# A change to a kernel

A Trainium2 kernel in raw Bass. Each change is traced through the code before it is run; then its result is given, and at the end why.

## The inputs

From the reference program:

~~~python
kernel_name = 'mk_gnn_resnorm_d2_gnn_r8_74b7f2'
~~~

The reference program's inputs, by name, type and shape:

~~~text
x: float32 [12500, 128]
src: int32 [400000]
dst: int32 [400000]
edge_attr_64: float32 [400000, 64]
L0_gnn_W1: float32 [128, 192]
L0_gnn_b1: float32 [128]
L0_gnn_W2: float32 [128, 128]
L0_gnn_b2: float32 [128]
L0_gnn_Wih: float32 [384, 128]
L0_gnn_bih: float32 [384]
L0_gnn_Whh: float32 [384, 128]
L0_gnn_bhh: float32 [384]
L1_gnn_weight: float32 [128, 128]
L1_gnn_root_weight: float32 [128, 128]
L1_gnn_bias: float32 [128]
~~~

## The kernel

This version passes the check below. Parts that the changes do not touch are left out, as marked.

~~~python
from contextlib import ExitStack
import concourse.bass as bass
from concourse import mybir
fp32 = mybir.dt.float32
fp16 = mybir.dt.float16
fp8 = mybir.dt.float8e3
int32 = mybir.dt.int32
ALU = mybir.AluOpType
ACT = mybir.ActivationFunctionType
AX = mybir.AxisListType
NODES, EDGES, D, DE = 12500, 400000, 128, 64
P = 128
TILES = EDGES // P
BT = 5
BLOCKS = TILES // BT
BE = BT * P
SEGW = 32
GN = 4
# ... lines 19 to 22 left out
NP = CH * LO
GP = NP // GN
W = NP // P
GR = P // GN
# ... lines 27 to 36 left out
SCALE = 2048.0
WB = 7
# ... lines 39 to 42 left out
EPS = 1e-5
# ... lines 44 to 47 left out
HEAD = 2
# ... lines 49 to 52 left out
C, LOS = 49, 256
# ... lines 54 to 56 left out
GB = 10
PAIRS = GB // 2
PH = 32
PT = 5
PN = PT * P
OPEN = 36
ITER = 18
# ... lines 64 to 69 left out
RING = 7
# ... lines 71 to 76 left out
class Place:
# ... lines 78 to 84 left out
    def sem(self, name):
        sem = self.ctx.enter_context(self.nc.semaphore(self.prefix + name))
# ... lines 87 to 92 left out
def reach(eng, sem, value):
    if not isinstance(value, int) or value > 0:
        eng.wait_ge(sem, value)
# ... lines 96 to 114 left out
def prologue(nc, h):
# ... lines 116 to 127 left out
    with ExitStack() as ctx:
# ... lines 129 to 134 left out
        c1, lo = dst4[:].bitcast(fp32), src4[:].bitcast(fp32)
# ... lines 136 to 145 left out
        before, less, prev = m.sb("before", [C, LOS]), m.sb("less", [C, LOS]), m.sb("prev", [C, 1])
        first = m.sb("first", [C, P])
# ... lines 148 to 172 left out
        hi_ready, c1_ready, lo_int, lo_ready = m.sem("hi_ready"), m.sem("c1_ready"), m.sem("lo_int"), m.sem("lo_ready")
# ... lines 174 to 181 left out
        made, kept, sums, moved, own_step = m.sem("made"), m.sem("kept"), m.sem("sums"), m.sem("moved"), m.sem("own_step")
# ... lines 183 to 237 left out
        def _(act):
# ... lines 239 to 249 left out
            def e_copy(n):
# ... lines 251 to 254 left out
                tiles = pair_tiles(n)
# ... lines 256 to 338 left out
        def _(dve):
# ... lines 340 to 438 left out
            def folded_weights():
# ... lines 440 to 449 left out
                V.tensor_tensor(h.root1[:], h.root[:], h.ident[:], ALU.add).then_inc(kept, 1)
                V.tensor_tensor(h.wext[:, 0:D], h.weight[:], w127[:], ALU.subtract).then_inc(kept, 1)
# ... lines 452 to 475 left out
        def _(pe):
# ... lines 477 to 503 left out
            def rows_before():
                pe.wait_ge(scan, 3)
                nc.tensor.matmul(psm[0:C, LOS:LOS + 1], upper[:], cum[:, LOS - 1:LOS], start=True, stop=True).then_inc(prev_ready, 1)
            def turn_first():
                pe.wait_ge(scan, 7)
                nc.tensor.transpose(psm[:, 384:384 + C], first[:], h.ident[0:C, 0:C]).then_inc(turned, 1)
# ... lines 510 to 560 left out
class Phase:
    def __init__(self, i, p, tiles=PT, col=0):
        self.i, self.p, self.tiles, self.col = i, p, tiles, col
    def n(self, per, plus=0):
        return self.i * per + (self.p * per + plus)
YR = 5
# ... lines 567 to 577 stand in the diff
    for c in range(OPEN):
        body(Step(0, c))
    for c in range(OPEN, BLOCKS):
        p, k = divmod(c - OPEN, PH)
        body(Step(0, c), k, Phase(0, p))
def stream(nc, h):
    with ExitStack() as ctx:
        m = Place(nc, ctx, "stream")
        acc = m.sb("acc", [P, ACC])
        sums = m.sb("sums", [D, NP])
# ... lines 588 to 593 left out
        col1 = [m.sb(f"col1{k}", [P, GB, LOS], fp16) for k in range(2)]
        a_sb = [m.sb(f"a_sb{k}", [P, PAIRS, 2 * LOS], fp8) for k in range(AR)]
        xt, xq = m.sb("xt", [D, PN]), m.sb("xq", [P, PT, D])
        deg2 = m.sb("deg2", [2, PN])
        rz, nn = m.sb("rz", [P, PT, 2 * D]), m.sb("nn", [P, PT, D])
        df, vb = m.sb("df", [P, PT, D]), m.sb("vb", [P, PT, D])
        st, mv = m.sb("st", [P, PT, 6]), m.sb("mv", [P, PT, 2])
        var, std, rstd = m.sb("var", [P, PT]), m.sb("std", [P, PT]), m.sb("rstd", [P, PT])
        tt = xb = m.sb("xb", [P, PT, D])
        xtb, rb = m.sb("xtb", [D, PT, P]), m.sb("rb", [P, PT, D])
        z = [m.sb("z0", [P, PT, 2, D], fp16), m.sb("z1", [P, 3, 2, D], fp16)]
        strip = [m.sb(f"strip{k}", [P, PT, LOS], fp8) for k in range(RING)]
        late = [m.sb(f"late{k}", [P, 3, LOS], fp8) for k in range(RING)]
# ... lines 607 to 614 left out
        pse2 = m.ps("pse", 1024)
        pse = [pse2[:, 512 * k:512 * (k + 1)] for k in range(2)]
        psa4 = m.ps("psa", 2048)
        psa = [psa4[:, 512 * k:512 * (k + 1)] for k in range(3)]
        psw = [m.ps(f"psw{k}") for k in range(2)]
        ramp_bank = psa4[:, 1536:2048]
# ... lines 621 to 626 stand in the diff
        idx_in, ea_in, a_stored = h.idx_in, h.ea_in, m.sems("a_stored", AR)
        e_done, sum_done, relu_done = m.sem("e_done"), m.sem("sum_done"), m.sem("relu_done")
        seg1_ready, agg_done = m.sem("seg1_ready"), m.sem("agg_done")
        twin_ready, hot_ready, a_done, a_out = m.sem("twin_ready"), m.sem("hot_ready"), m.sem("a_done"), m.sem("a_out")
        ea_ready, cleared, rolled = m.sem("ea_ready"), m.sem("cleared"), m.sem("rolled")
        xt_in, deg_in, ones_set = m.sem("xt_in"), m.sem("deg_in"), m.sem("ones_set")
        xq_turned, xq_ready, g_done, rz_ready = m.sem("xq_turned"), m.sem("xq_ready"), m.sem("g_done"), m.sem("rz_ready")
        rh_done, t_ready, n_ready, mix = m.sem("rh_done"), m.sem("t_ready"), m.sem("n_ready"), m.sem("mix")
        v_done, stats, var_ready, std_ready = m.sem("v_done"), m.sem("stats"), m.sem("var_ready"), m.sem("std_ready")
        rstd_ready, xb_ready, hi_ready, z_ready = m.sem("rstd_ready"), m.sem("xb_ready"), m.sem("hi_ready"), m.sem("z_ready")
        x_turned, xtb_ready, r_done, r_ready = m.sem("x_turned"), m.sem("xtb_ready"), m.sem("r_done"), m.sem("r_ready")
        r_stored, strip_in, late_in = m.sem("r_stored"), m.sems("strip_in", RING), m.sems("late_in", RING)
        strip_done, strip_added, ramp_set = m.sem("strip_done"), m.sem("strip_added"), m.sem("ramp_set")
# ... lines 640 to 645 left out
        LAST = [Phase(0, ITER), Phase(0, ITER + 1, 3, PN)]
# ... lines 647 to 652 left out
        def _(sp):
# ... lines 654 to 660 left out
            def load_phase(ph):
                n = ph.tiles * P
                sp.wait_ge(g_done, ph.n(PT, 1))
                sp.dma_start(xt[:, 0:n], h.xT[:, bass.ds(ph.n(PN), n)]).then_inc(xt_in, 16)
                sp.dma_start(deg2[0:1, 0:n], h.deg[:, bass.ds(ph.n(PN), n)]).then_inc(deg_in, 16)
            def load_strip(ph, c, to, arrived):
                n, at = ph.tiles * (P // 2), ph.n(PN // 2)
                for e in range(2):
                    sp.dma_start(to[e::2, 0:ph.tiles, :].bitcast(fp16),
                                 h.A[at // AG][e * C + c:e * C + c + 1, at % AG * LH:(at % AG + n) * LH].rearrange("a (t g l) -> (a g) t l", g=64, l=LH)
                                 ).then_inc(arrived, 16)
            def store_r(ph):
                n = ph.tiles * P
                sp.wait_ge(r_ready, ph.n(1, 1))
                sp.dma_start(h.r[bass.ds(ph.n(PN), n), :].rearrange("(t p) f -> p t f", p=P), rb[:, 0:ph.tiles]).then_inc(r_stored, 16)
            def body(s, k=None, ph=None):
                if k == 0:
                    load_phase(ph)
                if s.c % (PH // 2) == 8 and s.c > PH // 2:
                    load_idx(s.back(-8), min(PH // 2, BLOCKS - s.c - 8))
# ... lines 681 to 697 stand in the diff
                            reach(sp, strip_done, ph.n(C))
# ... lines 699 to 723 stand in the diff
                if s.c < AHEAD:
                    return
                if s.c % (PH // 2) == 0:
                    pool.wait_ge(idx_in[s.c // (PH // 2) % 2], s.turn(PH, 16))
                reach(pool, relu_done, s.times(1, 1 - YR))
                reach(pool, e_done, s.times(2, -6))
                for t in range(BT):
                    nc.gpsimd.indirect_dma_start(
                        out=yg[s.c % YR][:, t, :], out_offset=None, in_=h.y,
                        in_offset=bass.IndirectOffsetOnAxis(ap=idx[s.c // (PH // 2) % 2][:, s.c % (PH // 2), t:t + 1], axis=0)
                    ).then_inc(gathered[s.c % YR], 16)
            block_loop(pool, body)
# ... lines 736 to 746 stand in the diff
        def _(act):
            def store_a(s):
                act.wait_ge(a_out, s.times(PAIRS, PAIRS))
# ... lines 750 to 755 left out
            def gate_work(k, ph):
                T = ph.tiles
                if k == 2:
                    act.wait_ge(xq_turned, ph.n(1, 1))
                    for lo in range(0, T, 4):
# ... lines 761 to 773 stand in the diff
                act.wait_ge(x_turned, ph.n(1, 1))
                for lo in range(0, T, 4):
# ... lines 776 to 794 stand in the diff
                for j in range(PAIRS):
                    act.wait_ge(a_done, s.times(PAIRS, j + 1))
                    nc.scalar.copy(a_sb[s.c % AR][0:RW, j, :], psa[BANK[j]][0:RW, :], saturate=False).then_inc(a_out, 1)
                    if j == 1 and s.c >= 1:
                        store_a(s.back(1))
                    if j == 1 and k is not None:
                        early_gate_work(k, ph)
                    if j == 3:
                        relu(s)
                if k is not None:
                    gate_work(k, ph)
# ... lines 806 to 814 stand in the diff
                n = len(strips_in(q))
                nc.scalar.copy(degs[:, 4 * q:4 * q + 2 * n].rearrange("p (c e) -> p c e", e=2),
                               made[:, 2 * (q % 2):2 * (q % 2) + n, D:2 * D + 2:D + 1]).then_inc(degs_kept, 1)
            def deviation(q):
                n = sub(q)
                act.wait_ge(fstats, 8 * q + 2 * n)
                nc.scalar.activation(fstd[q % 2][:, 0:n], fmv[q % 2][:, 0:n, 1], ACT.Sqrt, bias=tiny[:, 0:1]).then_inc(fstd_ready, 1)
            def norm(q):
# ... lines 823 to 825 left out
                for x in range(sub(q)):
                    nc.scalar.activation(pair[q % 2][:, x, :], oo[q % 2][:, x, :], ACT.Identity, bias=fmid[q % 2][:, x:x + 1],
                                         scale=frstd[q % 2][:, x:x + 1]).then_inc(out_ready, 1)
# ... lines 829 to 844 left out
            for x in range(AR):
                act.wait_ge(a_stored[x], 16 * uses(x, BLOCKS))
        @block.vector
        def _(dve):
# ... lines 849 to 854 left out
            def add_segment(s, at):
                dve.wait_ge(e_done, s.times(2, 4 if s.c < BLOCKS - 1 else 3))
                reach(dve, agg_done, s.times(1))
                V.tensor_tensor(acc[:, bass.ds(at, SEGW)], acc[:, bass.ds(at, SEGW)], pse[1][:, 2 * D:2 * D + SEGW],
                                ALU.add).then_inc(agg_done, 1)
            def add_gathered(s, half):
                lo, hi = ((0, 3), (3, BT))[half]
# ... lines 862 to 864 left out
                V.tensor_tensor(yg[s.c % YR][:, lo:hi, :], pse[half][:, 0:(hi - lo) * D].rearrange("p (t d) -> p t d", d=D),
                                yg[s.c % YR][:, lo:hi, :], ALU.add).then_inc(sum_done, 1)
# ... lines 867 to 870 left out
            def twin_of(s, kind, lo, hi, n):
                return twin[s.c % 2][:, kind, lo:hi, :].unsqueeze(2).broadcast_to([P, hi - lo, n // 2, 2])
            def paired(n, groups):
                return ramp[:, 0:n].rearrange("p (a b) -> p a b", b=2).unsqueeze(1).broadcast_to([P, groups, n // 2, 2])
            def rows(s):
                dve.wait_ge(twin_ready, s.times(1, 1))
                reach(dve, a_done, s.times(PAIRS, -PAIRS))
                V.tensor_tensor(row1[s.c % 2][:].rearrange("p g (a b) -> p g a b", b=2), paired(RW, GB),
                                twin_of(s, 0, 0, GB, RW), ALU.is_equal)
            def cols(s, half):
                lo, hi = ((0, 6), (6, GB))[half]
                V.tensor_tensor(col1[s.c % 2][:, lo:hi, :].rearrange("p g (a b) -> p g a b", b=2), paired(LOS, hi - lo),
                                twin_of(s, 1, lo, hi, LOS), ALU.is_equal).then_inc(hot_ready, 1)
# ... lines 884 to 886 left out
                                tall(ramp[:, 0:SEGW], BT), ALU.is_equal).then_inc(seg1_ready, 1)
            def add_strip(ph, c):
# ... lines 889 to 932 stand in the diff
                V.scalar_tensor_tensor(zz[:, 0:T, 1, 0:D - 1], xb[:, 0:T, 0:D - 1], SCALE, zz[:, 0:T, 0, 0:D - 1], ALU.mult,
                                       ALU.subtract).then_inc(z_ready, 1)
            def root_sum(ph):
                T = ph.tiles
                dve.wait_ge(r_done, ph.n(1, 1))
# ... lines 938 to 944 stand in the diff
                dve.wait_ge(g_done, ph.n(PT, PT + 1))
                dve.wait_ge(agg_done, ph.n(PH, OPEN + PH - 1))
                V.tensor_copy(acc[:, 0:PN], acc[:, PN:2 * PN]).then_inc(rolled, 1)
                dve.wait_ge(rolled, ph.n(3, 1))
                V.tensor_copy(acc[:, PN:ACC - PN], acc[:, 2 * PN:ACC]).then_inc(rolled, 1)
                dve.wait_ge(rolled, ph.n(3, 2))
                V.memset(acc[:, ACC - PN:], 0.0).then_inc(rolled, 1)
                dve.wait_ge(rolled, ph.n(3, 3))
            def body(s, k=None, ph=None):
                if s.c >= 1:
                    x = (s.c - 4) % 4 if k is None else k % 8
                    if s.c < 4:
                        x = s.c - 1
                        if x == 0:
# ... lines 959 to 965 stand in the diff
                        if n in done:
# ... lines 967 to 974 stand in the diff
                if s.c < 4:
                    V.memset(sums[:, s.c * (NP // 4):(s.c + 1) * (NP // 4)], 0.0).then_inc(cleared, 1)
# ... lines 977 to 979 left out
                add_at(0)
                if more:
                    rows(nxt)
                add_at(1)
                if more:
                    cols(nxt, 0)
# ... lines 986 to 998 stand in the diff
            V.memset(acc[:], 0.0).then_inc(cleared, 1)
            for k in range(2):
# ... lines 1001 to 1008 left out
            V.memset(tiny[:], EPS).then_inc(ones_set, 1)
            V.tensor_copy(ramp_bank[:, 0:LOS // 2], h.iota_lo[:, 0:LOS].bitcast(fp32)).then_inc(ramp_set, 1)
# ... lines 1011 to 1013 left out
            for x in range(2):
                cols(Step(0, 0), x)
# ... lines 1016 to 1026 stand in the diff
                dve.wait_ge(degs_kept, q + 1)
                V.tensor_scalar(inv[q % 2][:, 0:sub(q)], degs[:, 4 * q:4 * q + sub(q)], 1.0, SCALE, ALU.max, ALU.mult).then_inc(inv_max, 1)
            def invert(q):
                dve.wait_ge(inv_max, q + 1)
                V.reciprocal(inv[q % 2][:, 0:sub(q)], inv[q % 2][:, 0:sub(q)]).then_inc(inv_ready, 1)
            def output(q):
# ... lines 1033 to 1035 left out
                for x in range(sub(q)):
                    V.scalar_tensor_tensor(oo[q % 2][:, x, :], made[:, 2 * (q % 2) + x // 2, x % 2 * (D + 1):x % 2 * (D + 1) + D],
                                           inv[q % 2][:, x:x + 1], rr[q % 3][:, x, :], ALU.mult, ALU.add).then_inc(o_ready, 1)
            def moments(q):
                for x in range(sub(q)):
                    dve.wait_ge(o_ready, 4 * q + x + 1)
                    V.bn_stats(fst[:, x, :], oo[q % 2][:, x, :]).then_inc(fstats, 1)
                for x in range(sub(q)):
                    dve.wait_ge(fstats, 8 * q + sub(q))
                    V.bn_aggr(fmv[q % 2][:, x, :], fst[:, x, :]).then_inc(fstats, 1)
            def spread(q):
                dve.wait_ge(fstd_ready, q + 1)
                reach(dve, out_ready, 4 * (q - 1))
                V.reciprocal(frstd[q % 2][:, 0:sub(q)], fstd[q % 2][:, 0:sub(q)]).then_inc(frstd_ready, 1)
            def middle(q):
                dve.wait_ge(frstd_ready, q + 1)
                V.scalar_tensor_tensor(fmid[q % 2][:, 0:sub(q)], fmv[q % 2][:, 0:sub(q), 0], -1.0, frstd[q % 2][:, 0:sub(q)], ALU.mult, ALU.mult
                                       ).then_inc(fmid_ready, 1)
            dve.wait_ge(cleared, 5)
            for q in range(QP + 2):
                if q < QP:
# ... lines 1057 to 1063 stand in the diff
                    spread(q - 2)
                if 1 <= q <= QP:
                    invert(q - 1)
# ... lines 1067 to 1071 left out
            V.tensor_reduce(degsum[:], degs[:], AX.X, ALU.add).then_inc(deg_summed, 1)
            dve.wait_ge(deg_total, 1)
            V.scalar_tensor_tensor(h.right[:], pse[0][0:1, 0:1], float(EDGES), h.right[:], ALU.is_equal, ALU.mult).then_inc(told, 1)
# ... lines 1075 to 1078 left out
        def _(pe):
# ... lines 1080 to 1088 left out
            def edge_product(s, half):
                lo, hi = ((0, 3), (3, BT))[half]
                reach(pe, sum_done, s.times(2, half - 1))
                for t in range(lo, hi):
                    last = nc.tensor.matmul(pse[half][:, (t - lo) * D:(t - lo + 1) * D], ea[s.c % 2][:, t * P:(t + 1) * P],
                                            h.w1b[:], start=True, stop=True)
                last.then_inc(e_done, 1)
            def counts(s, j):
                if j in (0, 3):
                    pe.wait_ge(hot_ready, s.times(2, 1 if j == 0 else 2))
                reach(pe, a_out, s.times(PAIRS, SPENT[j]))
                for e in range(2):
                    last = nc.tensor.matmul(psa[BANK[j]][0:RW, e * LOS:(e + 1) * LOS], row1[s.c % 2][:, 2 * j + e, :],
                                            col1[s.c % 2][:, 2 * j + e, :], start=True, stop=True)
                last.then_inc(a_done, 1)
            def accumulate(bank, zz, tiles, lo, hi, first=True, final=True):
                for n in range(lo, hi):
                    last = nc.tensor.matmul(bank[:, 0:LOS], zz[:, n // 2, n % 2, :], tiles[:, n // 2, :],
                                            start=(first and n == 0), stop=(final and n == hi - 1))
                return last
            def unit(ph, u):
# ... lines 1110 to 1115 stand in the diff
                        pe.wait_ge(strip_added, ph.n(C, c - 1))
                last = accumulate(psw[c % 2], z[0], strip[c % RING], PT * e, PT * (e + 1), True, e == 1)
                if e:
                    last.then_inc(strip_done, 1)
            def gate_work(k, ph):
# ... lines 1121 to 1138 stand in the diff
                    nc.tensor.matmul(w[:], deg2[:, t * P:(t + 1) * P], h.bias2[:], start=True, stop=False)
                    nc.tensor.matmul(w[:, 0:3 * D], acc[:, ph.col + t * P:ph.col + (t + 1) * P], h.wc[:], start=False, stop=False)
                    nc.tensor.matmul(w[:, D:], xt[:, t * P:(t + 1) * P], h.whh[:], start=False,
                                     stop=True).then_inc(g_done, 1)
                if k == 0 and ph.p and not ph.col:
                    reach(pe, strip_added, ph.n(C))
# ... lines 1145 to 1154 stand in the diff
                    last = nc.tensor.transpose(psw[t // 4][:, t % 4 * P:(t % 4 + 1) * P], xb[:, t, :], h.ident[:])
                last.then_inc(x_turned, 1)
# ... lines 1157 to 1167 stand in the diff
                pe.wait_ge(ea_in[s.c % 2], s.turn(2, 16))
                edge_product(s, 0)
                counts(s, 0)
                next_unit()
                counts(s, 1)
                next_unit()
# ... lines 1174 to 1176 left out
                edge_product(s, 1)
                next_unit()
                counts(s, 3)
# ... lines 1180 to 1185 stand in the diff
            pe.wait_ge(ea_ready, 4)
            pe.wait_ge(ones_set, 5)
            block_loop(pe, body)
            gate_work(2, LAST[1])
            def node_part(t):
                w = gate_bank(LAST[1], t)
# ... lines 1192 to 1199 stand in the diff
                node_part(t)
            pe.wait_ge(agg_done, BLOCKS)
# ... lines 1202 to 1229 stand in the diff
                                            h.wext[:], start=True, stop=True)
                last.then_inc(prod_done, 1)
            for c in range(C + 1):
# ... lines 1233 to 1239 stand in the diff
            nc.tensor.matmul(pse[0][0:1, 0:1], degsum[:], h.ones[:, 0:1], start=True, stop=True).then_inc(deg_total, 1)
def general(nc, h, layer):
    with ExitStack() as ctx:
# ... lines 1243 to 1252 left out
        pse = m.ps("pse", 1024)
# ... lines 1254 to 1289 left out
        def _(act):
            with unsorted(act):
                with act.Fori(0, BLOCKS) as b:
                    act.wait_ge(e_done, b + 1) if layer == 0 else act.wait_ge(gathered, (b + 1) * (16 * BT))
                    nc.scalar.activation(hid[:], pse[:, 0:BE].rearrange("p (t d) -> p t d", d=D) if layer == 0
                                         else got[:], ACT.Copy if layer else ACT.Relu).then_inc(hid_ready, 1)
# ... lines 1296 to 1298 left out
        def _(dve):
            V = nc.vector
            with unsorted(dve):
# ... lines 1302 to 1309 left out
                with dve.Fori(0, BLOCKS) as b:
# ... lines 1311 to 1314 left out
                    with dve.Fori(0, CH // 2) as pair:
                        for k in range(2):
# ... lines 1317 to 1319 left out
                            V.tensor_scalar(key[1 - k][:], key[k][:], -float(LO), None,
                                            ALU.add).then_inc(key_ready, 1)
                            dve.wait_ge(summed, b * CH + pair * 2 + (k + 1))
                            at = bass.ds(pair * (2 * LO) + k * LO, LO)
                            V.tensor_tensor(h.agg[:, at], h.agg[:, at], psf[:, 0:LO], ALU.add).then_inc(added, 1)
                            V.tensor_tensor(dsum[:, at], dsum[:, at], psg[:, 0:LO], ALU.add).then_inc(added, 1)
# ... lines 1326 to 1367 left out
def recover(nc, h):
    BC = WB * P
    with ExitStack() as ctx:
        m = Place(nc, ctx, "recover")
        xt = [m.sb(f"gxt{k}", [D, BC]) for k in range(2)]
        xq = [m.sb(f"gxq{k}", [P, WB, D]) for k in range(2)]
        deg2 = [m.sb(f"deg2{k}", [2, BC]) for k in range(2)]
        ag = [m.sb(f"ag{k}", [D, WB, P]) for k in range(2)]
        rz = [m.sb(f"rz{k}", [P, WB, 2 * D]) for k in range(2)]
        tt = [m.sb(f"tt{k}", [P, WB, D]) for k in range(2)]
        nn = [m.sb(f"nn{k}", [P, WB, D]) for k in range(2)]
        df = m.sb("df", [P, WB, D])
        vb = [m.sb(f"vb{k}", [P, WB, D]) for k in range(2)]
        st, mvb = m.sb("st", [P, WB, 6]), m.sb("mvb", [P, WB, 2])
# ... lines 1382 to 1384 left out
        ones_set, ag_ready, g_done, rz_ready = m.sem("ones_set"), m.sem("ag_ready"), m.sem("g_done"), m.sem("rz_ready")
        rh_done, t_ready, n_ready = m.sem("rh_done"), m.sem("t_ready"), m.sem("n_ready")
        mix, v_done, stats, v_kept, own_step = m.sem("mix"), m.sem("v_done"), m.sem("stats"), m.sem("v_kept"), m.sem("own_step")
        var, std = m.sb("var", [P, W]), m.sb("std", [P, W])
        rstd = m.sb("rstd", [P, W])
        xb, xtb, rb, base = xq, ag, tt, nn
        pst = [big[:, 1024 * k:1024 * (k + 1)] for k in range(2)]
        psr = [big[:, 1024 * (k + 2):1024 * (k + 3)] for k in range(2)]
        moments, xb_ready = m.sem("moments"), m.sem("xb_ready")
        turned, xtb_ready, r_done, rb_ready = m.sem("turned"), m.sem("xtb_ready"), m.sem("r_done"), m.sem("rb_ready")
        r_stored, x_stored, base_ready = m.sems("r_stored", 2), m.sems("x_stored", 2), m.sem("base_ready")
# ... lines 1396 to 1402 left out
        def _(sp):
            with unsorted(sp):
# ... lines 1405 to 1416 left out
                def norm():
                    def store_r(s):
                        k = s.c % 2
                        sp.wait_ge(rb_ready, s.times(1, 1))
                        for d in range(GN):
                            sp.dma_start(h.r.rearrange("(g w d) f -> d g w f", w=W, d=GN)[d, :, bass.ds(s.times(WB), WB), :],
                                         rb[k][d * GR:(d + 1) * GR]).then_inc(r_stored[k], 16)
# ... lines 1424 to 1493 left out
        def _(dve):
            with unsorted(dve):
                def gate():
                    V = nc.vector
                    def blend(s):
                        k = s.c % 2
                        dve.wait_ge(n_ready, s.times(1, 1))
                        dve.wait_ge(xq_in[k], s.turn(2, 16))
                        reach(dve, stats, s.times(2 * WB + 1))
                        V.tensor_tensor(df[:], xq[k][:], nn[k][:], ALU.subtract).then_inc(mix, 1)
                        dve.wait_ge(mix, s.times(3, 1))
                        V.tensor_tensor(df[:], df[:], rz[k][:, :, D:], ALU.mult).then_inc(mix, 1)
                        V.tensor_tensor(nn[k][:], nn[k][:], xq[k][:], ALU.add).then_inc(mix, 1)
                        dve.wait_ge(mix, s.times(3, 3))
                        reach(dve, v_kept, s.times(1, -1))
                        V.tensor_tensor(vb[k][:], df[:], nn[k][:], ALU.add).then_inc(v_done, 1)
                        dve.wait_ge(v_done, s.times(1, 1))
                        dve.sem_inc(own_step, 1)
                        for w in range(WB):
                            V.bn_stats(st[:, w, :], vb[k][:, w, :]).then_inc(stats, 1)
                        dve.wait_ge(stats, s.times(2 * WB + 1, WB))
                        dve.sem_inc(own_step, 1)
                        for w in range(WB):
                            V.bn_aggr(mvb[:, w, :], st[:, w, :]).then_inc(stats, 1)
                        dve.wait_ge(stats, s.times(2 * WB + 1, 2 * WB))
                        V.tensor_copy(h.mv[:, bass.ds(s.times(WB), WB), :], mvb[:]).then_inc(stats, 1)
# ... lines 1520 to 1613 left out
    f.st, f.mv = m.sb("fst", [SM, SJ, 6]), m.sb("fmv", [SM, SJ, 2])
    f.var, f.std, f.rstd = m.sb("fvar", [SM, SJ]), m.sb("fstd", [SM, SJ]), m.sb("frstd", [SM, SJ])
# ... lines 1616 to 1619 left out
    f.added, f.var_ready, f.std_ready, f.out_ready = m.sem("fadded"), m.sem("var_ready"), m.sem("std_ready"), m.sem("out_ready")
# ... lines 1621 to 1641 left out
        last = nc.tensor.matmul(f.ps[k][0:SM, j * D:(j + 1) * D], f.mean[k][:, j * SM:(j + 1) * SM], h.weight[:],
                                start=True, stop=True)
# ... lines 1644 to 1648 left out
    V = nc.vector
# ... lines 1650 to 1657 left out
    V = nc.vector
# ... lines 1659 to 1734 left out
        h.weight, h.root, h.root1 = m.sb("weight", [D, D]), m.sb("root", [D, D]), m.sb("root1", [D, D])
# ... lines 1736 to 1771 left out
def layouts(x, src, dst, edge_attr_64, L0_gnn_W1, L0_gnn_b1, L0_gnn_W2, L0_gnn_b2, L0_gnn_Wih, L0_gnn_bih, L0_gnn_Whh,
# ... lines 1773 to 1776 left out
    tiles = padded.reshape(GR, W, GN, D).transpose(2, 0, 1, 3).reshape(P, W, D)
# ... lines 1778 to 1802 left out
~~~

## The check

Each version is built for the chip and then run in the instruction-level simulator with its race detector on. The run must end, and the outputs must be finite and agree with the reference within bounds. A version can fail by a data race, a semaphore race, a deadlock, NaN or inf, wrong values, a read of memory that it has not written, or a refusal by the build. The simulator fills memory that was never written with NaN and refuses most reads of bytes that still belong to an earlier tile. The race detector takes semaphore waits and drains, with what follows from them, as order. Queue order serves between TensorE's matmuls and transposes, except in the row-tile case below; on another engine it does not order a compute instruction's write after an earlier compute instruction's read, whatever the distance. It also counts as data races, when nothing orders them, two engines on one PSUM bank and 32-partition quadrant, reads included; two matmuls from different row tiles of one tiling mode into one bank and quadrant; and two Pool instructions in which different Q7 cores both read or both write the same 16 partitions, the cores being counted from each operand's start partition. A wait on an engine's compute instruction covers its earlier compute instructions. Most reads of SBUF or PSUM bytes last written under another tensor's name are refused, padding included.

## Change 1, to the kernel above

~~~diff
--- before.py
+++ after.py
@@ -567,11 +567,19 @@
 UNITS = {k: 5 for k in range(12, PH)}
 UNITS[PH - 1] = UNITS[PH - 11] = 4
 assert sum(UNITS.values()) == TS
-def units_of(k):
-    first = sum(UNITS[x] for x in UNITS if x < k)
-    return list(range(first, first + UNITS.get(k, 0)))
-def strips_of(k):
-    return [u // 2 for u in units_of(k) if u % 2 == 0]
+LAST_UNITS = {8: 5, 9: 5, 10: 5, 11: 5, 12: 6}
+STREAMED = sum(LAST_UNITS.values()) // 2
+EARLY = STREAMED + 11
+def units_of(k, p):
+    table = UNITS if p < ITER else LAST_UNITS
+    first = sum(table[x] for x in table if x < k)
+    return list(range(first, first + table.get(k, 0)))
+def strips_of(k, p):
+    return [u // 2 for u in units_of(k, p) if u % 2 == 0]
+def gates_at(k, ph):
+    if ph.p == ITER:
+        return {3: [0, 1], 4: [2, 3], 5: [4]}.get(k, [])
+    return [k - 3] if 3 <= k < 3 + ph.tiles else []
 def uses(x, n):
     return (n + AR - 1 - x) // AR
 def block_loop(eng, body):
@@ -621,6 +629,8 @@
         ramp = ramp_bank[:, 0:LOS // 2].bitcast(fp16)
         last_bank = [pse[0], pse[1], psw[1], psw[0]]
         made = psa4[:].rearrange("p (c x) -> p c x", x=512)
+        def root_bank(ph):
+            return psa if ph.p == ITER else psw
         def gate_bank(ph, t):
             return (ramp_bank, psw[1], psw[0])[t] if ph.col else psw[t % 2]
         gathered = h.gathered + m.sems("gathered_more", YR - 4)
@@ -681,17 +691,13 @@
                 reach(sp, e_done, s.times(2, -2))
                 if s.c >= 2:
                     sp.dma_start(ea[s.c % 2][0:DE], h.ea_blocks[bass.ds(s.times(1), 1)]).then_inc(ea_in[s.c % 2], 16)
-                if k == 9:
+                if k == (9 if ph and ph.p < ITER else 6):
                     for x in range(AR):
                         sp.wait_ge(a_stored[x], 16 * uses(x, PH * (ph.p + 1)))
-                if k == 9 and ph.p == ITER:
+                if k == 8 and ph.p == ITER:
                     load_phase(LAST[1])
-                if k == 10 and ph.p == ITER:
-                    sp.wait_ge(strip_done, ITER * C)
-                    for c in range(RING - 1):
-                        load_strip(ph, c, strip[c % RING], strip_in[c % RING])
-                if k is not None and ph.p < ITER:
-                    for c in strips_of(k + 1):
+                if k is not None:
+                    for c in strips_of(k + 1, ph.p):
                         if c >= RING:
                             sp.wait_ge(strip_done, ph.n(C, c - RING + 1))
                         elif c == 0:
@@ -699,25 +705,32 @@
                         load_strip(ph, c, strip[c % RING], strip_in[c % RING])
                 if k == 3 and ph.p:
                     store_r(Phase(0, ph.p - 1))
-                if k == 12 and ph.p == ITER:
-                    store_r(ph)
             sp.sem_inc(r_stored, 1)
             sp.wait_ge(ones_set, 1)
             sp.wait_ge(h.deg_stored, 16)
             block_loop(sp, body)
+            def load_late(c):
+                if c >= RING:
+                    sp.wait_ge(strip_done, ITER * C + EARLY + c - RING + 1)
+                load_strip(LAST[1], c, late[c % RING], late_in[c % RING])
+            def load_last(c):
+                before = c - RING + 1
+                sp.wait_ge(strip_done, ITER * C + (before if before <= EARLY else EARLY + before))
+                load_strip(LAST[0], c, strip[c % RING], strip_in[c % RING])
+            for c in range(STREAMED, STREAMED + RING):
+                load_last(c)
             for x in range(AR):
                 sp.wait_ge(a_stored[x], 16 * uses(x, BLOCKS))
-            def load_late(c):
-                load_strip(LAST[1], c, late[c % RING], late_in[c % RING])
-            for c in range(RING - 1):
+            for c in range(RING):
                 load_late(c)
+            store_r(LAST[0])
+            for c in range(STREAMED + RING, EARLY + RING):
+                load_last(c)
             store_r(LAST[1])
-            for c in range(C):
-                if c + RING - 1 < C:
-                    if c >= 1:
-                        sp.wait_ge(strip_done, ITER * C + c)
-                    load_strip(LAST[0], c + RING - 1, strip[(c - 1) % RING], strip_in[(c - 1) % RING])
-                    load_late(c + RING - 1)
+            for c in range(RING, C):
+                load_late(c)
+                if EARLY + RING <= c:
+                    load_last(c)
         @block.gpsimd
         def _(pool):
             def body(s, k=None, ph=None):
@@ -736,11 +749,12 @@
             def load_r(q):
                 if q >= 3:
                     pool.wait_ge(o_ready, 4 * (q - 2))
-                if q == (ITER + 1) * PN // (2 * LOS):
-                    pool.wait_ge(r_stored, 16 * (ITER + 2) + 1)
+                for p in (ITER, ITER + 1):
+                    if q == p * PN // (2 * LOS):
+                        pool.wait_ge(r_stored, 16 * (p + 1) + 1)
                 pool.dma_start(rr[q % 3][:, 0:sub(q), :], h.r[2 * q * LOS:(2 * q * LOS + sub(q) * P), :].rearrange("(e p) f -> p e f", p=P)).then_inc(r_in[q % 3], 16)
             pool.wait_ge(relu_done, BLOCKS)
-            pool.wait_ge(r_stored, 16 * (ITER + 1) + 1)
+            pool.wait_ge(r_stored, 16 * ITER + 1)
             for q in range(QP):
                 load_r(q)
         @block.scalar
@@ -761,13 +775,13 @@
                         hi = min(lo + 4, T)
                         last = nc.scalar.copy(xq[:, lo:hi, :], psw[lo // 4][:, 0:(hi - lo) * D].rearrange("p (t d) -> p t d", d=D))
                     last.then_inc(xq_ready, 1)
-                if 3 <= k < 3 + T:
-                    t = k - 3
+                for t in gates_at(k, ph):
                     act.wait_ge(g_done, ph.n(PT, t + 2))
                     nc.scalar.activation(rz[:, t, :], gate_bank(ph, t)[:, D:3 * D], ACT.Sigmoid).then_inc(rz_ready, 1)
                 if k == 0 and ph.p and not ph.col:
                     keep_x(Phase(0, ph.p - 1))
-                if k == 11 and ph.p >= ITER:
+                if k == 7 and ph.p == ITER:
+                    high_half(ph)
                     keep_x(ph)
             def keep_x(ph):
                 T = ph.tiles
@@ -776,19 +790,27 @@
                     hi = min(lo + 4, T)
                     last = nc.scalar.copy(xtb[:, lo:hi, :], psw[lo // 4][:, 0:(hi - lo) * P].rearrange("p (t d) -> p t d", d=P))
                 last.then_inc(xtb_ready, 1)
+            def squash(ph):
+                T = ph.tiles
+                act.wait_ge(t_ready, ph.n(PT, T))
+                nc.scalar.activation(nn[:, 0:T], tt[:, 0:T], ACT.Tanh).then_inc(n_ready, 1)
+            def root_of_variance(ph):
+                T = ph.tiles
+                act.wait_ge(var_ready, ph.n(1, 1))
+                nc.scalar.activation(std[:, 0:T], var[:, 0:T], ACT.Sqrt).then_inc(std_ready, 1)
+            def high_half(ph):
+                T = ph.tiles
+                act.wait_ge(xb_ready, ph.n(1, 1))
+                if not ph.col:
+                    reach(act, strip_done, ph.n(C))
+                nc.scalar.activation(z[1 if ph.col else 0][:, 0:T, 0, 0:D - 1], xb[:, 0:T, 0:D - 1], ACT.Copy, scale=SCALE).then_inc(hi_ready, 1)
             def early_gate_work(k, ph):
-                T = ph.tiles
-                if k == 9:
-                    act.wait_ge(t_ready, ph.n(PT, T))
-                    nc.scalar.activation(nn[:, 0:T], tt[:, 0:T], ACT.Tanh).then_inc(n_ready, 1)
-                if k == 10:
-                    act.wait_ge(var_ready, ph.n(1, 1))
-                    nc.scalar.activation(std[:, 0:T], var[:, 0:T], ACT.Sqrt).then_inc(std_ready, 1)
-                if k == 11:
-                    act.wait_ge(xb_ready, ph.n(1, 1))
-                    if not ph.col:
-                        reach(act, strip_done, ph.n(C))
-                    nc.scalar.activation(z[1 if ph.col else 0][:, 0:T, 0, 0:D - 1], xb[:, 0:T, 0:D - 1], ACT.Copy, scale=SCALE).then_inc(hi_ready, 1)
+                if k == (9 if ph.p < ITER else 6):
+                    squash(ph)
+                if k == (10 if ph.p < ITER else 7):
+                    root_of_variance(ph)
+                if k == 11 and ph.p < ITER:
+                    high_half(ph)
             def body(s, k=None, ph=None):
                 if s.c >= AR:
                     act.wait_ge(a_stored[s.c % AR], s.turn(AR, 16, 1))
@@ -806,9 +828,12 @@
             act.sem_inc(xtb_ready, 1)
             block_loop(act, body)
             store_a(Step(0, BLOCKS - 1))
-            for k in range(12):
-                early_gate_work(k, LAST[1])
+            for k in range(2, 6):
                 gate_work(k, LAST[1])
+            squash(LAST[1])
+            root_of_variance(LAST[1])
+            high_half(LAST[1])
+            keep_x(LAST[1])
             act.wait_ge(ones_set, 6)
             def keep_degrees(q):
                 act.wait_ge(prod_done, strips_in(q)[-1] + 1)
@@ -889,44 +914,49 @@
                 dve.wait_ge(strip_done, ph.n(C, c + 1))
                 V.tensor_tensor(sums[:, c * LOS:(c + 1) * LOS], sums[:, c * LOS:(c + 1) * LOS],
                                 psw[c % 2][:, 0:LOS], ALU.add).then_inc(strip_added, 1)
+            def candidate(ph, t):
+                w = gate_bank(ph, t)
+                dve.wait_ge(rz_ready, ph.n(PT, t + 1))
+                V.tensor_tensor(tt[:, t, :], rz[:, t, 0:D], w[:, 3 * D:], ALU.mult).then_inc(rh_done, 1)
+                dve.wait_ge(rh_done, ph.n(PT, t + 1))
+                V.tensor_tensor(tt[:, t, :], tt[:, t, :], w[:, 0:D], ALU.add).then_inc(t_ready, 1)
+            def blend(ph):
+                T = ph.tiles
+                dve.wait_ge(n_ready, ph.n(1, 1))
+                V.tensor_tensor(df[:, 0:T], xq[:, 0:T], nn[:, 0:T], ALU.subtract).then_inc(mix, 1)
+                dve.wait_ge(mix, ph.n(3, 1))
+                V.tensor_tensor(df[:, 0:T], df[:, 0:T], rz[:, 0:T, D:], ALU.mult).then_inc(mix, 1)
+                V.tensor_tensor(nn[:, 0:T], nn[:, 0:T], xq[:, 0:T], ALU.add).then_inc(mix, 1)
+                dve.wait_ge(mix, ph.n(3, 3))
+                V.tensor_tensor(vb[:, 0:T], df[:, 0:T], nn[:, 0:T], ALU.add).then_inc(v_done, 1)
+                dve.wait_ge(v_done, ph.n(1, 1))
+                for t in range(T):
+                    V.bn_stats(st[:, t, :], vb[:, t, :]).then_inc(stats, 1)
+                dve.wait_ge(stats, ph.n(2 * PT, T))
+                for t in range(T):
+                    V.bn_aggr(mv[:, t, :], st[:, t, :]).then_inc(stats, 1)
+                dve.wait_ge(stats, ph.n(2 * PT, 2 * T))
+                V.tensor_scalar(var[:, 0:T], mv[:, 0:T, 1], EPS, None, ALU.add).then_inc(var_ready, 1)
+            def centre(ph):
+                T = ph.tiles
+                dve.wait_ge(std_ready, ph.n(1, 1))
+                V.reciprocal(rstd[:, 0:T], std[:, 0:T]).then_inc(rstd_ready, 1)
+                dve.wait_ge(rstd_ready, ph.n(1, 1))
+                dve.wait_ge(xtb_ready, ph.n(1, 1))
+                for t in range(T):
+                    last = V.tensor_scalar(xb[:, t, :], vb[:, t, :], mv[:, t, 0:1], rstd[:, t:t + 1],
+                                           ALU.subtract, ALU.mult)
+                last.then_inc(xb_ready, 1)
             def gate_work(k, ph):
-                T = ph.tiles
-                if 4 <= k < 4 + T:
-                    t = k - 4
-                    w = gate_bank(ph, t)
-                    dve.wait_ge(rz_ready, ph.n(PT, t + 1))
-                    V.tensor_tensor(tt[:, t, :], rz[:, t, 0:D], w[:, 3 * D:], ALU.mult).then_inc(rh_done, 1)
-                    dve.wait_ge(rh_done, ph.n(PT, t + 1))
-                    V.tensor_tensor(tt[:, t, :], tt[:, t, :], w[:, 0:D], ALU.add).then_inc(t_ready, 1)
-                if k == 9:
-                    dve.wait_ge(n_ready, ph.n(1, 1))
-                    V.tensor_tensor(df[:, 0:T], xq[:, 0:T], nn[:, 0:T], ALU.subtract).then_inc(mix, 1)
-                    dve.wait_ge(mix, ph.n(3, 1))
-                    V.tensor_tensor(df[:, 0:T], df[:, 0:T], rz[:, 0:T, D:], ALU.mult).then_inc(mix, 1)
-                    V.tensor_tensor(nn[:, 0:T], nn[:, 0:T], xq[:, 0:T], ALU.add).then_inc(mix, 1)
-                    dve.wait_ge(mix, ph.n(3, 3))
-                    V.tensor_tensor(vb[:, 0:T], df[:, 0:T], nn[:, 0:T], ALU.add).then_inc(v_done, 1)
-                    dve.wait_ge(v_done, ph.n(1, 1))
-                    for t in range(T):
-                        V.bn_stats(st[:, t, :], vb[:, t, :]).then_inc(stats, 1)
-                    dve.wait_ge(stats, ph.n(2 * PT, T))
-                    for t in range(T):
-                        V.bn_aggr(mv[:, t, :], st[:, t, :]).then_inc(stats, 1)
-                    dve.wait_ge(stats, ph.n(2 * PT, 2 * T))
-                    V.tensor_scalar(var[:, 0:T], mv[:, 0:T, 1], EPS, None, ALU.add).then_inc(var_ready, 1)
-                if k == 10:
-                    dve.wait_ge(std_ready, ph.n(1, 1))
-                    V.reciprocal(rstd[:, 0:T], std[:, 0:T]).then_inc(rstd_ready, 1)
-                    dve.wait_ge(rstd_ready, ph.n(1, 1))
-                    dve.wait_ge(xtb_ready, ph.n(1, 1))
-                    for t in range(T):
-                        last = V.tensor_scalar(xb[:, t, :], vb[:, t, :], mv[:, t, 0:1], rstd[:, t:t + 1],
-                                               ALU.subtract, ALU.mult)
-                    last.then_inc(xb_ready, 1)
-                if k == 1 and ph.p and not ph.col:
+                if ph.p < ITER:
+                    for t in gates_at(k - 1, ph):
+                        candidate(ph, t)
+                if k == (9 if ph.p < ITER else 6):
+                    blend(ph)
+                if k == 10 and ph.p < ITER:
+                    centre(ph)
+                if k == 1 and ph.p:
                     root_sum(Phase(0, ph.p - 1))
-                if k == 12 and ph.p >= ITER:
-                    root_sum(ph)
             def low_half(ph):
                 T, zz = ph.tiles, z[1 if ph.col else 0]
                 dve.wait_ge(hi_ready, ph.n(1, 1))
@@ -938,7 +968,7 @@
                 dve.wait_ge(r_stored, ph.n(16, 1))
                 for lo in range(0, T, 4):
                     hi = min(lo + 4, T)
-                    last = V.tensor_tensor(rb[:, lo:hi, :], psw[lo // 4][:, 0:(hi - lo) * D].rearrange("p (t d) -> p t d", d=D),
+                    last = V.tensor_tensor(rb[:, lo:hi, :], root_bank(ph)[lo // 4][:, 0:(hi - lo) * D].rearrange("p (t d) -> p t d", d=D),
                                            tall(h.bias_b[:], hi - lo), ALU.add)
                 last.then_inc(r_ready, 1)
             def roll(ph):
@@ -959,7 +989,7 @@
                             read_places(s, 3)
                     elif x == 0:
                         read_places(s, 4 if k is None else min(8, BLOCKS + 1 - s.c))
-                units = units_of(k) if k is not None and ph.p < ITER else []
+                units = units_of(k, ph.p) if k is not None else []
                 done = {n: u // 2 for n, u in enumerate(units) if u % 2}
                 def add_at(*slots):
                     for n in slots:
@@ -967,8 +997,11 @@
                             add_strip(ph, done[n])
                 if k == 0:
                     dve.wait_ge(cleared, 5)
-                if k == 12:
-                    gate_work(k, ph)
+                if k is not None and ph.p == ITER:
+                    for t in gates_at(k - 1, ph):
+                        candidate(ph, t)
+                    if k == 8:
+                        low_half(ph)
                 nxt = s.back(-1)
                 more = s.c < BLOCKS - 1
                 add_gathered(s, 0)
@@ -986,13 +1019,15 @@
                 add_gathered(s, 1)
                 if s.c >= 1:
                     add_segment(s.back(1), seg_at[x])
-                if k == 11:
+                if k == 11 and ph.p < ITER:
                     low_half(ph)
+                if k == 7 and ph.p == ITER:
+                    centre(ph)
                 add_at(2)
                 if more:
                     cols(nxt, 1)
-                add_at(3, 4)
-                if k is not None and k != 12:
+                add_at(3, 4, 5)
+                if k is not None:
                     gate_work(k, ph)
                 if k == PH - 1:
                     roll(ph)
@@ -1016,11 +1051,23 @@
             dve.wait_ge(cleared, 1)
             block_loop(dve, body)
             add_segment(Step(0, BLOCKS - 1), seg_at[TAIL % 8])
-            for k in range(11):
-                gate_work(k, LAST[1])
+            root_sum(LAST[0])
+            def add_early(lo, hi):
+                for c in range(lo, hi):
+                    dve.wait_ge(strip_done, ITER * C + c + 1)
+                    V.tensor_tensor(sums[:, c * LOS:(c + 1) * LOS], sums[:, c * LOS:(c + 1) * LOS],
+                                    pse[c % 2][:, 0:LOS], ALU.add).then_inc(strip_added, 1)
+            for t in range(LAST[1].tiles):
+                candidate(LAST[1], t)
+            add_early(STREAMED, STREAMED + 3)
+            blend(LAST[1])
+            add_early(STREAMED + 3, STREAMED + 7)
+            centre(LAST[1])
+            add_early(STREAMED + 7, STREAMED + 9)
             low_half(LAST[1])
+            add_early(STREAMED + 9, EARLY)
             def add_last(c):
-                dve.wait_ge(strip_done, ITER * C + c + 1)
+                dve.wait_ge(strip_done, ITER * C + EARLY + c + 1)
                 V.tensor_tensor(sums[:, c * LOS:(c + 1) * LOS], sums[:, c * LOS:(c + 1) * LOS],
                                 last_bank[c % 4][:, 0:LOS], ALU.add).then_inc(strip_added, 1)
             def count(q):
@@ -1057,7 +1104,7 @@
                     for c in strips_in(q):
                         add_last(c)
                 if q == 0:
-                    gate_work(12, LAST[1])
+                    root_sum(LAST[1])
                 if 1 <= q <= QP:
                     count(q - 1)
                 if q >= 2:
@@ -1110,6 +1157,8 @@
                 c, e = u // 2, u % 2
                 if u == 0:
                     pe.wait_ge(z_ready, ph.n(1, 1))
+                    if ph.p == ITER:
+                        pe.wait_ge(xtb_ready, ph.n(1, 2))
                 if e == 0:
                     pe.wait_ge(strip_in[c % RING], ph.n(32 * (C // RING), 32 * (c // RING + 1)))
                     if c >= 2:
@@ -1121,18 +1170,17 @@
                 T = ph.tiles
                 if k == 2:
                     pe.wait_ge(xt_in, ph.n(16, 16))
-                    reach(pe, strip_added, ph.n(C) if not ph.col else ITER * C)
+                    reach(pe, strip_added, ph.n(C) if not ph.col else ITER * C + STREAMED)
                     reach(pe, r_ready, ph.n(1))
                     for t in range(T):
                         last = nc.tensor.transpose(psw[t // 4][:, t % 4 * D:(t % 4 + 1) * D],
                                                    xt[:, t * P:(t + 1) * P], h.ident[:])
                     last.then_inc(xq_turned, 1)
-                if 3 <= k < 3 + T:
-                    t = k - 3
+                for t in gates_at(k, ph):
                     w = gate_bank(ph, t)
                     if t == 0:
                         pe.wait_ge(deg_in, ph.n(16, 16))
-                        pe.wait_ge(agg_done, ph.n(PH, OPEN) if not ph.col else BLOCKS)
+                        pe.wait_ge(agg_done, ph.n(PH, OPEN))
                         pe.wait_ge(xq_ready, ph.n(1, 1))
                     if t >= 2:
                         pe.wait_ge(t_ready, ph.n(PT, t - 1))
@@ -1145,10 +1193,8 @@
                     turn_x(Phase(0, ph.p - 1))
                 if k == 1 and ph.p and not ph.col:
                     root_product(Phase(0, ph.p - 1))
-                if k == 10 and ph.p >= ITER:
+                if k == 7 and ph.p == ITER:
                     turn_x(ph)
-                if k == 11 and ph.p >= ITER:
-                    root_product(ph)
             def turn_x(ph):
                 pe.wait_ge(xb_ready, ph.n(1, 1))
                 for t in range(ph.tiles):
@@ -1157,11 +1203,11 @@
             def root_product(ph):
                 pe.wait_ge(xtb_ready, ph.n(1, 2))
                 for t in range(ph.tiles):
-                    last = nc.tensor.matmul(psw[t // 4][:, t % 4 * D:(t % 4 + 1) * D], xtb[:, t, :], h.root1[:],
+                    last = nc.tensor.matmul(root_bank(ph)[t // 4][:, t % 4 * D:(t % 4 + 1) * D], xtb[:, t, :], h.root1[:],
                                             start=True, stop=True)
                 last.then_inc(r_done, 1)
             def body(s, k=None, ph=None):
-                units = units_of(k) if k is not None and ph.p < ITER else []
+                units = units_of(k, ph.p) if k is not None else []
                 def next_unit():
                     if units:
                         unit(ph, units.pop(0))
@@ -1180,6 +1226,7 @@
                 next_unit()
                 counts(s, 4)
                 next_unit()
+                next_unit()
                 if k is not None:
                     gate_work(k, ph)
             pe.sem_inc(g_done, 1)
@@ -1192,8 +1239,10 @@
                 nc.tensor.matmul(w[:], deg2[:, t * P:(t + 1) * P], h.bias2[:], start=True, stop=False)
                 nc.tensor.matmul(w[:, D:], xt[:, t * P:(t + 1) * P], h.whh[:], start=False, stop=False)
             pe.wait_ge(deg_in, LAST[1].n(16, 16))
+            node_part(0)
+            pe.wait_ge(a_out, BLOCKS * PAIRS)
+            root_product(LAST[0])
             pe.wait_ge(seg1_ready, BLOCKS)
-            node_part(0)
             segment(Step(0, BLOCKS - 1)).then_inc(e_done, 1)
             pe.wait_ge(xq_ready, LAST[1].n(1, 1))
             for t in (1, 2):
@@ -1202,28 +1251,32 @@
             for t in range(3):
                 nc.tensor.matmul(gate_bank(LAST[1], t)[:, 0:3 * D], acc[:, PN + t * P:PN + (t + 1) * P], h.wc[:], start=False,
                                  stop=True).then_inc(g_done, 1)
-            def first_part(c):
-                accumulate(last_bank[c % 4], z[0], strip[c % RING], 0, 2 * PT, True, False)
-            pe.wait_ge(z_ready, ITER + 1)
-            for c in range(HEAD):
+            def first_part(bank, c, final):
                 pe.wait_ge(strip_in[c % RING], 32 * (C // RING) * ITER + 32 * (c // RING + 1))
-                first_part(c)
-            gate_work(10, LAST[1])
+                return accumulate(bank, z[0], strip[c % RING], 0, 2 * PT, True, final)
+            for c in range(STREAMED, EARLY):
+                if c >= STREAMED + 2:
+                    pe.wait_ge(strip_added, ITER * C + c - 1)
+                first_part(pse[c % 2], c, True).then_inc(strip_done, 1)
+            turn_x(LAST[1])
             def last_unit(c):
-                if c >= HEAD:
-                    pe.wait_ge(strip_in[c % RING], 32 * (C // RING) * ITER + 32 * (c // RING + 1))
-                pe.wait_ge(late_in[c % RING], 32 * (c // RING + 1))
+                bank = last_bank[c % 4]
                 if c == 0:
                     pe.wait_ge(z_ready, ITER + 2)
+                if c < 2:
+                    pe.wait_ge(strip_added, ITER * C + EARLY - 1 + (c + EARLY + 1) % 2)
                 if c == 3:
                     pe.wait_ge(r_ready, ITER + 2)
                 if c >= 4:
-                    pe.wait_ge(strip_added, ITER * C + c - 3)
-                if c >= HEAD:
-                    first_part(c)
-                accumulate(last_bank[c % 4], z[1], late[c % RING], 0, 6, False, True).then_inc(strip_done, 1)
+                    pe.wait_ge(strip_added, ITER * C + EARLY + c - 3)
+                if c >= EARLY:
+                    first_part(bank, c, False)
+                pe.wait_ge(late_in[c % RING], 32 * (c // RING + 1))
+                accumulate(bank, z[1], late[c % RING], 0, 6, c < EARLY, True).then_inc(strip_done, 1)
             def product(c):
-                pe.wait_ge(strip_added, ITER * C + c + 1)
+                pe.wait_ge(strip_added, ITER * C + EARLY + c + 1)
+                if c == 0:
+                    pe.wait_ge(r_ready, ITER + 1)
                 reach(pe, o_ready, 4 * (c // 2 - 1))
                 for e in range(2):
                     last = nc.tensor.matmul(made[:, c % 4, e * (D + 1):(e + 1) * (D + 1)], sums[:, c * LOS + e * P:c * LOS + (e + 1) * P],
@@ -1233,7 +1286,7 @@
                 if c < C:
                     last_unit(c)
                 if c == 0:
-                    gate_work(11, LAST[1])
+                    root_product(LAST[1])
                 if c >= 1:
                     product(c - 1)
             pe.wait_ge(deg_summed, 1)
~~~

### Trace

1. Hunks in order.
- Tables: `units_of(k, p)`, `strips_of(k, p)`, `gates_at`; new `LAST_UNITS`, `STREAMED`, `EARLY`.
- `root_bank`: psa for p == ITER, else psw.
- SP: the a_stored wait moves to k 6 in the last phase; `load_phase(LAST[1])` moves to k 8; strips stream in phase ITER; the `store_r` calls move; the tail uses `load_late` and `load_last`.
- Pool: r_stored thresholds change in `load_r`.
- ACT: `gates_at`; squash, variance root, high half and `keep_x` move to k 6 and 7; the tail is unrolled.
- DVE: `candidate`, `blend`, `centre`; `root_sum` moves for p >= ITER; `root_bank` is read; slot 5 and `low_half` at k 8; the tail gets `root_sum(LAST[0])` and `add_early`.
- PE: an xtb_ready wait in `unit`; the strip_added threshold in `gate_work`; `turn_x` at k 7; `root_product` for p >= ITER leaves `gate_work`; a sixth `next_unit`; the tail is reordered around `root_product(LAST[0])`, early strips in pse, and `last_unit`.

2. Constants. TILES = 400000/128 = 3125 and BLOCKS = 625. OPEN + 18*32 = 612, so phase 18 has blocks 612 to 624, k 0 to 12. C = 49, PT = 5, RING = 7. LAST_UNITS sums to 26, so STREAMED = 13 and EARLY = 24. Units: k 8 has 0-4, k 9 has 5-9, k 10 has 10-14, k 11 has 15-19, k 12 has 20-25.

3. Slots for units. Does k 12 fit six units? PE pops one per `next_unit()`, and a sixth is added. On DVE, `done` for units 20 to 25 has keys 1, 3, 5, and `add_at(3, 4, 5)` covers them. Strips 10, 11, 12 are all added, so strip_added ends the loop at 882 + 13 = 895.

4. SP strips of phase 18. k 7 loads 0, 1, 2; k 8 loads 3, 4; k 9 loads 5, 6, 7; k 10 loads 8, 9; k 11 loads 10, 11, 12. Strip 7 reuses slot 0 after `strip_done` 882 + 1; strip 0 is finished by PE at k 8. No cycle here. The A rows need 608 stored blocks, and at k 6 SP waits `16 * uses(x, PH * (ph.p + 1))` = 608 blocks, while ACT at s.c 618 has stored well past that.

5. Gates of phase 18. PE k 3 issues t 0 and 1, k 4 issues 2 and 3, k 5 issues 4. t = 2 waits t_ready 91, which comes from `candidate(ph, 0)` at the top of DVE body k 4. That one needs rz_ready from ACT k 3, itself needing g_done from PE k 3. t = 4 at PE k 5 waits t_ready 93, from the top of DVE k 5. The chain advances. g_done ends at 1 + 95 = 96, the value that `sp.wait_ge(g_done, ph.n(PT, 1))` wants for p 19, so xt and deg2 are free to reload.

6. Norm chain. ACT squash at k 6 waits t_ready 95, met by the top of DVE k 6. `blend` ends DVE k 6; ACT takes the root at k 7, DVE centres at k 7, PE `turn_x` runs at the end of k 7, and ACT does `high_half` and `keep_x` there. DVE `low_half` opens k 8; PE unit 0 waits z_ready 19 and `ph.n(1, 2)` = 20 of xtb_ready (its start increment plus 19). That orders the psw reads by `keep_x` before unit 0 overwrites psw. The loop itself finishes.

7. The root of phase 18. Formerly PE ran `root_product(ph)` at k 11 and DVE ran `root_sum(ph)` at k 12, both inside the loop; both lines are removed. In the loop there now remain only `if k == 1 and ph.p and not ph.col: root_product(Phase(0, ph.p - 1))` on PE and `if k == 1 and ph.p: root_sum(Phase(0, ph.p - 1))` on DVE. Phases 1 to 18 run them for roots 0 to 17, 18 times. After the loop r_done = 18 and r_ready = 18.

8. Which waits lived off the removed pair? PE's tail begins `block_loop(pe, body)`, then `gate_work(2, LAST[1])`. With k == 2 it does:
- `pe.wait_ge(xt_in, ph.n(16, 16))` = 320, met by SP at k 8.
- `reach(pe, strip_added, ... ITER * C + STREAMED)` = 895, met by step 3.
- `reach(pe, r_ready, ph.n(1))`: LAST[1] is Phase(0, 19, 3, PN), so n(1) = 0 + 19*1 = 19.
`reach` waits for any positive value, so PE blocks until r_ready is 19.

9. Who makes r_ready 19? Only `last.then_inc(r_ready, 1)` in `root_sum`. DVE issues `root_sum(LAST[0])` right after its loop and last `add_segment`, and it opens with `dve.wait_ge(r_done, ph.n(1, 1))` = 19. r_done rises only in `root_product`. The 19th is `root_product(LAST[0])`, which PE issues after `gate_work(2, LAST[1])`, `node_part(0)` and `pe.wait_ge(a_out, BLOCKS * PAIRS)`. PE therefore waits on r_ready 19 ahead of the instruction that it depends on.

10. Could an unseen start increment shift the counts? `store_r` waits r_ready at p + 1 before reading rb of phase p, and the new `product(0)` waits `r_ready, ITER + 1` for the root of LAST[0], `last_unit(3)` waits ITER + 2 for LAST[1]. All treat the value as the number of root sums finished. An offset of one would let `store_r` read rb before it is written, in the version that passes. On r_done, an extra one would let `root_sum` read before its product. Neither offset is compatible with the passing code.

11. DVE may already be stuck before `root_sum`: `add_segment(Step(0, 624), ...)` waits e_done `s.times(2, 3)` = 1251. Block e_done gives two per block, 1250, and the last comes from `segment(Step(0, BLOCKS - 1)).then_inc(e_done, 1)` in PE's tail, after the blocked `gate_work`. In the new PE order, that segment also follows the stuck wait. So DVE stops there first, and the cycle closes twice: DVE needs PE's segment, PE needs DVE's r_ready. Before the change PE's wait was met by a sum inside the loop.

12. A further look at that pair: were `gate_work(2, LAST[1])` passable, `root_product(LAST[0])` goes to psa after a_out 3125, and DVE reads through `root_bank(ph)`, also psa. The banks agree. Pool's load_r thresholds, 16*19 + 1 and 16*20 + 1, match the two late stores. No fault shows there, and none of this tail is reached.

13. Does anything earlier fail first? psw in `turn_x` at k 7 waits xb_ready, which follows the candidates on DVE; z[0] is rewritten after strip_done 882; xb aliases tt and is written after n_ready, std_ready. rz, vb and nn follow the same waits. No unordered pair appears in the loop.

14. Weighing. The circular wait holds on every schedule: PE on r_ready 19, whose producer needs r_done 19 (and e_done 1251) from later PE instructions. The other engines then starve behind PE, SP on strip_done and ACT on xq_turned. The forecast is a deadlock after the block loop.

Verdict before the run: it deadlocks (chance of passing: 3 in 100).

### Result

The version deadlocked.

~~~text
DeadlockException: Deadlock detected!
simulate(): machine quiescent with 29 timeline(s) still parked — deadlock:
  core 0 I-16703: parked on SemWait { wait: SyncWait { sync_type: semaphore, id: 237, ant_name: Some("stream_o_ready"), wait_mode: sem_ge_imm, wait_value: Some(4), wait_reg: None }, receive_overhead_ns: 8 }
  core 0 I-26560: parked on SemWait { wait: SyncWait { sync_type: semaphore, id: 191, ant_name: Some("stream_xq_turned"), wait_mode: sem_ge_imm, wait_value: Some(20), wait_reg: None }, receive_overhead_ns: 8 }
  core 0 I-43734: parked on SemWait { wait: SyncWait { sync_type: semaphore, id: 176, ant_name: Some("stream_e_done"), wait_mode: sem_ge_imm, wait_value: Some(1251), wait_reg: None }, receive_overhead_ns: 11 }
  core 0 I-5839: parked on SemWait { wait: SyncWait { sync_type: semaphore, id: 210, ant_name: Some("stream_r_ready"), wait_mode: sem_ge_imm, wait_value: Some(19), wait_reg: None }, receive_overhead_ns: 0 }
[cut]
~~~

## Trying a fix

Steps 8, 9 and 11 found it. The printed r_ready 19 line may be PE's or `store_r(LAST[0])` on SP; both wait for it. e_done 1251 is DVE's `add_segment`, and xq_turned 20 is ACT's. Root 18 now uses psa, so `gate_work(2, LAST[1])` needs only root sum 18.

~~~diff
--- before.py
+++ after.py
@@ -1172,5 +1172,5 @@
                     pe.wait_ge(xt_in, ph.n(16, 16))
                     reach(pe, strip_added, ph.n(C) if not ph.col else ITER * C + STREAMED)
-                    reach(pe, r_ready, ph.n(1))
+                    reach(pe, r_ready, ph.n(1) if not ph.col else ITER)
                     for t in range(T):
                         last = nc.tensor.transpose(psw[t // 4][:, t % 4 * D:(t % 4 + 1) * D],
~~~

r_ready reaches 18 at k 1 of phase 18, so PE can turn xq, issue `root_product(LAST[0])` and the last segment, and release DVE. The strip_added wait for 895 still covers the psw reads and DVE's earlier ramp reads before `node_part(0)`. The recounted tail thresholds close: early strips end at 906, products wait for r_ready 19. The risk is a race in the tail, which never ran before, or in a left-out line. Chance of passing: 85 in 100.

The patched version passed the check.

The run confirms that the tail now completes and that its order holds in the simulator; the patched version was not run on a chip. The patch cures the fault and gives up nothing: the root of phase 18 stays in the tail. "needs only root sum 18" means the 18th sum, that of root 17. That 895 covers DVE's ramp reads rests partly on left-out lines. Moving the root product ahead would not be enough alone: the last segment would have to move ahead too, or DVE would have to issue `root_sum(LAST[0])` before its last `add_segment`.

## Why change 1 failed

The deciding rule, from the code, is that an engine cannot pass a wait whose count depends on an instruction behind it on the same queue. Before the change, root 18's product and sum ran inside the loop, at k 11 and k 12, so the count did not depend on PE's tail. The wait protected psw, and root 17 is the last root sum that reads psw before these transposes. A chip would hang too.

The trace in hindsight. The trace's forecast was right. Steps 7 to 9 decided it, and step 11 found the second arm. Two clauses are false. Step 3 says that `add_at(3, 4, 5)` covers keys 1, 3 and 5; key 1 is covered by `add_at(1)`, and the count of 895 stands. The other is step 14, "SP on strip_done". SP's `load_last` for strips 13 to 19 waits at most for 882 + 13 = 895, which the loop already gave, and `load_late` for 0 to 6 waits on no strip. SP stops in `store_r(LAST[0])` on r_ready. Step 10 inferred the start values of r_ready and r_done without their printed lines; the parked wait shows that no unseen increment met it. The psa and Pool checks of step 12 concern a tail that the failing version did not reach; the patched version ran it and passed.

To carry over. When a counted step moves from a loop into a tail, recount every wait on its semaphore against the new issue order, especially waits by the engine that must later issue the producer's input.
